# A change to a kernel

A Trainium2 kernel in raw Bass for eight cores. Each change is traced through the code before it is run; then its result is given, and at the end why.

## The inputs

From the reference program:

~~~python
kernel_name = 'mk_macaron_d1_jaxref_4096_70c49c'
~~~

The reference program's inputs, by name, type and shape, before any split over the cores:

~~~text
L0_attn_x: float32 [2, 4096, 4096]
L0_attn_Wq: float32 [4096, 4096]
L0_attn_Wk: float32 [128, 4096]
L0_attn_Wv: float32 [128, 4096]
L0_attn_Wo: float32 [4096, 4096]
L0_ffn_W_base: float32 [4096, 4096]
L0_ffn_b_base: float32 [4096]
L0_ffn_W_router: float32 [8, 4096]
L0_ffn_A: float32 [8, 16, 4096]
L0_ffn_B: float32 [8, 4096, 16]
~~~

## The kernel

This version passes the check below. Parts that the changes do not touch are left out, as marked.

~~~python
import numpy as np
import concourse.bass as bass
import concourse.mybir as mybir
from concourse.bass_utils import run_bass_kernel_spmd
from collections import deque
from contextlib import ExitStack
F32 = mybir.dt.float32
BF16 = mybir.dt.bfloat16
AX = mybir.AxisListType
ALU = mybir.AluOpType
ACT = mybir.ActivationFunctionType
D = 4096
NC = 32
H = 32
DH = 128
OWN = 1024
# ... lines 17 to 21 left out
PE, ACE, DVE, POOL, SP = "tensor", "scalar", "vector", "gpsimd", "sync"
ENGS = (SP, POOL, ACE, DVE, PE)
class Prog:
# ... lines 25 to 27 left out
    def emit(self, e, fn, waits=(), inc=True):
        self.ops[e].append((fn, tuple(t for t in waits if t is not None), e if inc else None, 1))
        if inc:
            self.cnt[e] += 1
        return (e, self.cnt[e])
    def dma(self, e, sem, out, in_, waits=()):
        self.cnt.setdefault(sem, 0)
        self.cnt[sem] += 16
        self.ops[e].append((lambda q, o=out, i=in_: q.dma_start(out=o, in_=i),
                            tuple(t for t in waits if t is not None), sem, 16))
        return (sem, self.cnt[sem])
    def drain(self, e=DVE):
        self.ops[e].append((lambda v: v.drain(), (), None, 0))
    def now(self, e):
        return (e, self.cnt[e]) if self.cnt[e] else None
def resh(ap, shape):
    names = [chr(97 + i) for i in range(len(shape))]
    return ap.rearrange("p (" + " ".join(names) + ") -> p " + " ".join(names),
                        **{n: s for n, s in zip(names, shape)})
class Region:
    def __init__(self, t, off, words):
        self.t, self.off, self.end = t, off, off + words
    def f32(self, words, shape=None):
        o = self.off
        self.off += words
        assert self.off <= self.end, (self.off, self.end)
        ap = self.t[:, o:o + words]
        return resh(ap, shape) if shape else ap
    def bf16(self, n, shape=None):
        ap = self.f32((n + 1) // 2).bitcast(BF16)
        return resh(ap, shape) if shape else ap
    def sub(self, words):
        o = self.off
        self.off += words
        assert self.off <= self.end, (self.off, self.end)
        return Region(self.t, o, words)
    def again(self):
        return Region(self.t, self.off, self.end - self.off)
def build():
    nc = bass.Bass("TRN2", target_bir_lowering=False, dynamic_dma_scratch_size=2048)
    dt = lambda n, s, d=F32, k="ExternalInput": nc.dram_tensor(n, s, d, kind=k).ap()
    xp_h = dt("xp", [12, 128, NC * 128])
    xr_h = dt("xr", [3, NC, 128, 512])
    wb_h = dt("wb", [NC, 128, D])
    wq_h = dt("wq", [NC, 128, D])
    wo_h = dt("wo", [NC, 128, D])
    wk_h = dt("wk", [128, D])
    wv_h = dt("wv", [128, D])
    wa_h = dt("wa", [128, D])
    wr_h = dt("wr", [128, NC * 8])
    bs_h = dt("bs", [128, D])
    bb_h = dt("bb", [128, NC])
# ... lines 80 to 84 left out
    out_h = dt("out", [2, NC, 128, 512], F32, "ExternalOutput")
    x1h = dt("x1h", [3, NC, 128, 512], F32, "Internal")
    x2h = dt("x2h", [2, NC, 128, 512], F32, "Internal")
    ctx = ExitStack()
    E = ctx.enter_context
    arena = E(nc.sbuf_tensor("arena", [128, AW], F32))
    PS = E(nc.psum_tensor("PS", [128, 4096], F32))
    bank = lambda b: PS[:, b * 512:(b + 1) * 512]
    bankh = lambda b: PS[:, b * 512:(b + 1) * 512].bitcast(BF16)
    pr = Prog()
    root = Region(arena, 0, AW)
    cst = root.sub(1488)
    XCR = [root.sub(8192) for _ in range(3)]
    OR = root.sub(16384)
    WR = [root.sub(2048) for _ in range(3)]
    SGR = root.sub(4096)
    KVR = root.sub(4096)
    xc = [r.again().bf16(NC * 512, (NC, 512)) for r in XCR]
    wring = [r.bf16(NC * 128, (NC, 128)) for r in WR]
    hslot = [w[:, hf * 16:hf * 16 + 16, :] for w in wring for hf in range(2)]
    stg_r = SGR.again()
    stg = [stg_r.f32(2048) for _ in range(2)]
# ... lines 107 to 117 left out
    rst = cst.f32(NC * 8)
# ... lines 119 to 122 left out
    m1 = cst.f32(4)
    m2 = cst.f32(4)
# ... lines 125 to 129 left out
    msb = [cst.f32(128) for _ in range(2)]
    o1 = OR.again()
    ring_r = o1.sub(4736)
    ring4 = [ring_r.again().f32(4096)[:, k * 1024:(k + 1) * 1024] for k in range(4)]
    ring4 += [KVR.again().f32(4096)[:, k * 1024:(k + 1) * 1024] for k in range(4)]
    ring4 += [None] * 4 + [XCR[2].again().f32(8192)[:, k * 1024:(k + 1) * 1024] for k in range(8)]
# ... lines 136 to 138 left out
    f1 = dict(ar=f_ar,
              acc1=o1.f32(1536), acc2=o1.f32(1536))
    bbr = o1.sub(2048)
    f1["bb"] = bbr.again().bf16(D)
    kt = [bbr.f32(512) for _ in range(2)]
    csb = [bbr.f32(512) for _ in range(2)]
    hwr = o1.sub(768)
    f1["hw"] = hwr.bf16(EXT)
    rhr = o1.sub(1536)
    f1["rh"] = rhr.again().f32(1536)
    tabh = [rhr.f32(512) for _ in range(2)]
    xsr = o1.sub(2048)
    f1["xs"] = [xsr.f32(512) for _ in range(4)]
    tmr = o1.sub(1024)
    csr = [tmr.f32(512) for _ in range(2)] + csb
    sqr = o1.sub(1024)
    f1["sqs"] = [sqr.again().f32(1024)[:, k * 512:(k + 1) * 512] for k in range(2)]
    vTb = [sqr.bf16(512) for _ in range(2)]
    OT = OR.again().bf16(2 * H * 512, (2, H, 512))
# ... lines 158 to 178 stand in the diff
    krb = kvr.bf16(EXT)
    vext = kvr.bf16(NKC * 130, (NKC, 130))
    tab = [[kvr.f32(512) for _ in range(2)] for _ in range(2)]
    att = XCR[2].again()
    sgb = [att.bf16(3072) for _ in range(2)]
    rt1 = [att.f32(512) for _ in range(2)]
    rt2 = [att.f32(512) for _ in range(2)]
    qrb = [att.bf16(512) for _ in range(2)]
    utm = [att.f32(128) for _ in range(8)]
    obf = [att.bf16(128) for _ in range(8)]
    usm = [att.f32(16) for _ in range(2)]
    x2v = XCR[2].again().f32(8192)
    xbuf = [KVR.again().f32(4096), x2v[:, 0:4096], x2v[:, 4096:8192], SGR.again().f32(4096)]
# ... lines 192 to 199 left out
    def load_half(src, dst, tile=None, hf=0):
        k = stg_n[0] % 2
        stg_n[0] += 1
        assert all(q[0] != k for q in stg_q)
        stg_q.append((k, pr.dma(SP, "stg%d" % k, stg[k], src, [stg_free[k]]), dst, tile, hf))
    hfree = deque()
    def cast_half(extra=None, parts=1):
        k, g, dst, tile, hf = stg_q.pop(0)
        ws = [g, extra]
        if dst is None:
            n, toks = hfree.popleft()
            dst = hslot[n]
            ws += toks
            if hf is None:
                tile["n"].append(n)
            else:
                wt_done[tile]["w"][hf] = dst
                wt_done[tile]["n"][hf] = n
        elif tile is not None and tile >= 3 and hf == 0:
            free = wt_done[tile - 3].get("end")
            assert free is not None, tile
            ws.append(free)
        s3 = resh(stg[k], (16, 128))
        n = 16 // parts
        c = None
        for j in range(parts):
            c = pr.emit(ACE, lambda a, d=dst[:, j * n:(j + 1) * n, :], s=s3[:, j * n:(j + 1) * n, :]:
                        a.activation(d, s, ACT.Copy), ws if j == 0 else [])
        stg_free[k] = c
        if hf is None:
            tile["tok"].append(c)
        elif tile is not None:
            wt_done[tile]["tok"][hf] = c
        return c
    def stage(src, dst, extra=None, parts=1):
        load_half(src, dst, None, 0)
        return cast_half(extra, parts)
    wt_n = [0]
    wt_done = {}
    def wload(src, half=None, k=None):
# ... lines 240 to 244 left out
        for hf in ((0, 1) if half is None else (half,)):
            load_half(src[:, hf * 2048:(hf + 1) * 2048], w[:, hf * 16:(hf + 1) * 16, :], k, hf)
        return k
    def hload(src):
        k = wt_n[0]
        wt_n[0] += 1
        wt_done[k] = {"tok": [None, None], "w": [None, None], "n": [None, None]}
        for hf in range(2):
            load_half(src[:, hf * 2048:(hf + 1) * 2048], None, k, hf)
        return k
    def hend(k, tok):
        d = wt_done[k]
        for n in d.get("n", (2 * (k % 3), 2 * (k % 3) + 1)):
            hfree.append((n, [tok]))
    def wcast():
        cast_half()
        cast_half()
    def wtile(src, parts=1, half=None, k=None):
        k = wload(src, half, k)
        for _ in ((0, 1) if half is None else (half,)):
            cast_half(None, parts)
        return k
    g_n = [0]
    bank_free = {}
    def kpart(wk, rhs_t, rdy=(), stop=False, chunks=range(NC), g=None, per=None):
        w = wt_done[wk]["w"]
        tk = wt_done[wk]["tok"]
        if g is None:
# ... lines 273 to 275 left out
        tok = None
        for n, c in enumerate(chunks):
            ws = []
            if n == 0:
                ws = [tk[0], bank_free.get(b)] + list(rdy)
# ... lines 281 to 285 left out
            if per is not None:
# ... lines 287 to 289 left out
    def aphase_piece(f, xct, p, rdy, lo=None):
        b = 4 + p // 2
        o = (p % 2) * 256
        tok = None
        for c in range(NC):
            ws = list(rdy) + [ar_free[p // 2]] if c == 0 else []
            tok = pr.emit(PE, lambda t, c=c, b=b, o=o, p=p: t.matmul(
                bank(b)[:, o:o + 136], xct[:, c, p * 128:(p + 1) * 128], f["ar"][:, c, :],
# ... lines 298 to 300 left out
    def rcolumn(f, t, r_tok, b6_free):
        rh = f["rh"][:, t * 512:(t + 1) * 512]
        tok = None
        for p in range(4):
            tok = pr.emit(PE, lambda q, p=p: q.matmul(
                bank(6)[:, p:p + 1], rh[0:1, p * 128:(p + 1) * 128], one1[0:1, 0:1],
                start=True, stop=True), [r_tok, b6_free, c_set] if p == 0 else [], p == 3)
        return pr.emit(ACE, lambda a: a.activation(rcol, bank(6)[:, 0:4], ACT.Copy), [tok, gt["d"]])
    def gating(f, t, a_tok, rc):
        arv = resh(PS[:, 4 * 512:6 * 512], (4, 256))
        pr.emit(DVE, lambda v: v.tensor_copy(ltm, arv[:, :, 128:136]), [a_tok])
        pr.drain()
        pr.emit(DVE, lambda v: v.reduce_max(m1, ltm, axis=AX.X))
        pr.drain()
        b8 = lambda x: x.unsqueeze(2).broadcast_to([128, 4, 8])
        pr.emit(DVE, lambda v: v.tensor_tensor(eq1, ltm, b8(m1), ALU.is_equal))
        pr.drain()
        pr.emit(DVE, lambda v: v.scalar_tensor_tensor(msk, eq1, -1e30, ltm, ALU.mult, ALU.add))
        pr.drain()
        pr.emit(DVE, lambda v: v.reduce_max(m2, msk, axis=AX.X))
        pr.drain()
        pr.emit(DVE, lambda v: v.tensor_tensor(eq2, msk, b8(m2), ALU.is_equal))
        pr.emit(DVE, lambda v: v.tensor_tensor(dm, m1, m2, ALU.subtract))
        pr.drain()
        d = pr.emit(DVE, lambda v: v.tensor_tensor(dm, dm, rcol, ALU.mult), [rc])
        pr.emit(ACE, lambda a: a.activation(p1, dm, ACT.Sigmoid, scale=2.0), [d])
        return pr.emit(ACE, lambda a: a.activation(p2, dm, ACT.Sigmoid, scale=-2.0))
    def gated(f, t, s):
        arv = resh(PS[:, 4 * 512:6 * 512], (4, 256))
# ... lines 330 to 332 left out
        pr.drain()
        pr.emit(DVE, lambda v: v.tensor_tensor(eq1, eq1, eq2, ALU.add))
        pr.drain()
        h4 = resh(hwt, (4, 8, 16))
        tok = None
        for p in range(4):
            tok = pr.emit(DVE, lambda v, p=p: v.tensor_tensor(
                h4[:, p], resh(arv[:, p, 0:128], (8, 16)),
# ... lines 341 to 343 left out
    def gtrans(f, t, tok):
# ... lines 345 to 350 left out
        hw = pr.emit(ACE, lambda a: a.activation(
            f["hw"][:, t * 512:(t + 1) * 512], bankh(4)[:, 0:512], ACT.Copy), [tp])
        ar_free[0], ar_free[1] = hw, tok
        return hw
    def bpart(f, of, t, g, hw_tok):
        return pr.emit(PE, lambda q, b=g % 4: q.matmul(
            bank(b), f["bb"][:, of * 128:(of + 1) * 128], f["hw"][:, t * 512:(t + 1) * 512],
            start=False, stop=True), [hw_tok])
    ev_n = [0]
    xs_ld = {}
    xs_free = [[] for _ in range(4)]
    st_tok = {}
    def load_xs(f, n, src, extra=()):
        k = n % 4
        xs_ld[n] = pr.dma(SP, "xs%d" % k, f["xs"][k], src, list(xs_free[k]) + list(extra))
# ... lines 366 to 372 stand in the diff
        j = n % 2
        xs = f["xs"][k]
# ... lines 375 to 381 stand in the diff
            pr.drain()
            ev = pr.emit(DVE, lambda v: v.scalar_tensor_tensor(
# ... lines 384 to 390 stand in the diff
        st = pr.dma(POOL, "st%d" % k, dst, xs, [ev])
        st_tok[(kind, of, t)] = st
        free = [st]
        s = f["sqs"][j]
        if stat == "late":
            sb = s.bitcast(BF16)
            pr.emit(ACE, lambda a: a.activation(sb[:, 0:512], xs, ACT.Copy), [ev, sqs_free[j]])
            sq = pr.emit(ACE, lambda a: a.activation(sb[:, 512:1024], xs, ACT.Square))
            late.setdefault((kind, t), []).append((sb, sq, j))
            free.append(sq)
        elif stat:
            a1 = f["acc1"][:, t * 512:(t + 1) * 512]
            a2 = f["acc2"][:, t * 512:(t + 1) * 512]
            sq = pr.emit(ACE, lambda a: a.activation(s, xs, ACT.Square), [ev, sqs_free[j]])
            p = pr.emit(POOL, lambda q: q.tensor_tensor(a1, a1, xs, ALU.add), [ev, acc_tok.get((kind, t))])
            q2 = pr.emit(POOL, lambda q: q.tensor_tensor(a2, a2, s, ALU.add), [sq])
            acc_tok[(kind, t)] = q2
            sqs_free[j] = q2
            free += [p, sq]
        xs_free[k] = free
        return ev
    late = {}
    def stat_mm(f, kind, t, n, bm_, bs_, ws=()):
        if n == 0:
            for src, b in ((f["acc1"], bm_), (f["acc2"], bs_)):
                pr.emit(PE, lambda q, b=b, s_=src[:, t * 512:(t + 1) * 512]: q.matmul(
                    bank(b), onesf, s_, start=True, stop=False), [acc_tok[(kind, t)]] + list(ws), False)
        sb, sq, j = late[(kind, t)][n]
        pr.emit(PE, lambda q: q.matmul(bank(bm_), onesb, sb[:, 0:512], start=False, stop=(n == 2)), [sq], False)
        tok = pr.emit(PE, lambda q: q.matmul(bank(bs_), onesb, sb[:, 512:1024], start=False, stop=(n == 2)))
        sqs_free[j] = tok
        return tok
    def stat_end(f, t, bm_, bs_, tok):
        a1 = f["acc1"][:, t * 512:(t + 1) * 512]
        a2 = f["acc2"][:, t * 512:(t + 1) * 512]
        pr.emit(ACE, lambda a: a.activation(a1, bank(bm_), ACT.Copy), [tok])
# ... lines 427 to 447 stand in the diff
            return hslot[self.d["n"][k]]
        def s1(self, ws=()):
            self.t1 = pr.emit(DVE, lambda v: v.tensor_tensor(self.sw[0], self.w(0), self.w(1), ALU.add),
                              self.d["tok"][0:2] + list(ws))
        def s23(self, ws=()):
            pr.drain()
            self.t2 = pr.emit(DVE, lambda v: v.tensor_tensor(self.sw[1], self.sw[0], self.w(2), ALU.subtract),
                              self.d["tok"][2:3] + list(ws))
            self.t3 = pr.emit(DVE, lambda v: v.tensor_tensor(self.w(0), self.w(2), self.w(0), ALU.subtract))
        def s4(self, ws=()):
            pr.drain()
            self.t4 = pr.emit(DVE, lambda v: v.tensor_tensor(self.sw[2], self.w(3), self.sw[1], ALU.subtract),
                              self.d["tok"][3:4] + list(ws))
    ps_n = [0]
    pt_free = [None]
    def product(w, r, ws, low=()):
        b = ps_n[0] % 6
        ps_n[0] += 1
        tok = None
        for c in range(16):
            last = c == 15 and not low
            tok = pr.emit(PE, lambda q, c=c, last=last: q.matmul(
                bank(b), w[:, c, :], r[:, c, :], start=(c == 0), stop=last),
                [bank_free.get(b)] + list(ws) if c == 0 else [], last)
# ... lines 472 to 478 stand in the diff
        lo, hi = slice(0, 16), slice(16, 32)
# ... lines 480 to 512 stand in the diff
    SLOT = (0, 1, 2, 0, 1, 2, 0, 1, 0, 3, 0, 3)
    def load_piece(i):
        k = SLOT[i]
        for hf in range(2):
            ex = [stg_free[hf]] if k == 3 else [xb_free[k]]
            xp_ld[(i, hf)] = pr.dma(SP, "xp%d%s" % (k, "ab"[hf]), xbuf[k][:, hf * 2048:(hf + 1) * 2048],
                                    xp_h[i][:, hf * 2048:(hf + 1) * 2048], ex)
    msb_free = [None, None]
# ... lines 521 to 526 left out
    def xsl(i, hf=None):
        t, p = i // 4, i % 4
        cs = slice(0, NC) if hf is None else slice(hf * 16, hf * 16 + 16)
        return xc[t][:, cs, p * 128:(p + 1) * 128]
    def piece_cast(i):
        k = SLOT[i]
        for hf in range(2):
            x = resh(xbuf[k], (NC, 128))[:, hf * 16:hf * 16 + 16, :]
            cast_tok[(i, hf)] = pr.emit(ACE, lambda a, x=x, hf=hf: a.activation(xsl(i, hf), x, ACT.Copy),
                                        [xp_ld[(i, hf)]] + ([xb_free[1], xb_free[2]] if i == 8 else []))
    def piece_mean(i):
        mm = None
# ... lines 539 to 546 left out
        pr.drain()
        k = SLOT[i]
        ctr_tok[i] = xb_free[k] = pr.emit(DVE, lambda v: v.tensor_tensor(
            xsl(i), resh(xbuf[k], (NC, 128)), msb[j].unsqueeze(1).broadcast_to([128, NC, 128]), ALU.subtract))
        if k == 3:
            stg_free[0] = stg_free[1] = ctr_tok[i]
    def piece_ag(i):
# ... lines 554 to 556 left out
        tok = None
        for c in range(NC):
            ws = [ctr_tok[i], ar_tok, ar_free[p // 2], b7_free[0]] if c == 0 else []
            pr.emit(PE, lambda q, c=c: q.matmul(
                bank(b)[:, o:o + 136], xsl(i)[:, c, :], f1["ar"][:, c, :],
# ... lines 562 to 566 left out
    def rchain(f, t, src, tok):
        rh = f["rh"][:, t * 512:(t + 1) * 512]
        ln = pr.emit(ACE, lambda a: a.activation(rh, src, ACT.Ln, bias=eps4, scale=4.0), [tok, c_set])
        return ln, pr.emit(ACE, lambda a: a.activation(rh, rh, ACT.Exp, scale=-0.5), [ln])
# ... lines 571 to 574 left out
    def gate_a(t):
        G = resh(bank(7), (4, 128))
        D4 = resh(f_dg, (4, 128))
# ... lines 578 to 580 left out
        pr.drain()
        vc = pr.emit(DVE, lambda v: v.reduce_sum(f_vc, D4, axis=AX.X))
        ln = pr.emit(ACE, lambda a: a.activation(rcol, f_vc, ACT.Ln, bias=eps4, scale=4.0 / D), [vc, gt["d"]])
        rc = pr.emit(ACE, lambda a: a.activation(rcol, rcol, ACT.Exp, scale=-0.5), [ln])
        gate["s"] = gating(f1, t, ap_tok[4 * t + 3], rc)
    def gate_b(t):
        mm = pr.emit(PE, lambda q: q.matmul(bank(6), onesf, f_dg, start=True, stop=True),
                     [gate["dg"], b6_free[0]])
        dg_free[0] = mm
        b6_free[0], rh_ok[t] = rchain(f1, t, bank(6), mm)
    def gate_c(t):
        gate["hw"] = gated(f1, t, gate["s"])
    def gate_d(t):
        hw = gtrans(f1, t, gate["hw"])
        hw_tok[t] = (ACE, max(hw[1], bb_tok[1], rh_ok[t][1]))
# ... lines 596 to 600 left out
    c_cst = pr.dma(SP, "cst", rst, wr_h)
# ... lines 602 to 607 left out
    pr.ops[POOL].append((lambda q: q.drain(), (memz,), None, 0))
    W = {}
    W[0] = wtile(wb_h[0])
# ... lines 611 to 620 left out
    pr.emit(ACE, lambda a: a.activation(f1["ar"][:, :, 128:136], resh(rst, (NC, 8)), ACT.Copy), [c_cst])
    stage(wa_h[:, 0:2048], f1["ar"][:, 0:16, 0:128])
    ar_tok = stage(wa_h[:, 2048:4096], f1["ar"][:, 16:32, 0:128])
    load_piece(4)
    piece_cast(4)
    W[1] = wtile(wb_h[1])
    load_piece(5)
    piece_cast(5)
    W[2] = wtile(wb_h[2])
# ... lines 630 to 638 left out
    def f1_k(of, t, rdy=(), per=None):
        g, tok = kpart(W[of], xc[t], rdy, per=per)
# ... lines 641 to 643 left out
        of, t, g = pend.pop(0)
        mm = bpart(f1, of, t, g, hw_tok[t] if of < 3 else None)
# ... lines 646 to 648 left out
    def first(of, t, per=None):
# ... lines 650 to 679 left out
    for _ in range(3):
# ... lines 681 to 697 left out
    for _ in range(3):
# ... lines 699 to 709 left out
    def pair_load(key, src, t, c, slot, slot_key, waits):
        rg_ld[key] = pr.dma(SP, "rg%s" % slot_key, slot, src[t, c:c + 2].rearrange("c p n -> p c n"),
                            [rg_free.get(slot_key)] + list(waits))
# ... lines 713 to 730 left out
        for _ in range(k):
# ... lines 732 to 747 left out
    def cs_load(t, j, waits=()):
        cs = csr[2 * j:2 * j + 2]
        pr.dma(SP, "cs%d" % j, cs[0], cos_h[t], [cs_free[j]] + list(waits))
        cs_ld[t] = pr.dma(SP, "cs%d" % j, cs[1], sin_h[t])
    def x1_center(k):
        for _ in range(k):
# ... lines 754 to 767 left out
    for _ in range(3):
        f1_b()
    for of in range(3, 29):
# ... lines 771 to 783 left out
    def f1_late(t, n, ws=()):
        return stat_mm(f1, "ffn", t, n, MB[t][0], MB[t][1], ws)
    def f1_last(of, t, per=None):
        g, tok = kpart(W[of], xc[t], (), per=per)
        mm = bpart(f1, of, t, g, None)
# ... lines 789 to 802 left out
    g, tok, mm = f1_last(29, 2)
    f1_lev(29, 2, g, mm)
    g, tok, mm = f1_last(30, 2, at(18, lambda: f1_late(2, 0, stat_ws)))
    f1_lev(30, 2, g, mm)
    g, tok, mm = f1_last(31, 2, at(18, lambda: f1_late(2, 1)))
    f1_lev(31, 2, g, mm)
    xdone[2] = tok
    g, tok, mm = f1_last(29, 0, at(18, lambda: f1_late(2, 2)))
# ... lines 811 to 813 left out
    g, tok, mm = f1_last(30, 0, at(18, lambda: f1_late(0, 0, stat_ws)))
    x1_center(4)
    f1_lev(30, 0, g, mm)
    g, tok, mm = f1_last(31, 0, at(18, lambda: f1_late(0, 1)))
# ... lines 818 to 820 left out
    g, tok, mm = f1_last(29, 1, at(18, lambda: f1_late(0, 2)))
# ... lines 822 to 827 left out
    g, tok, mm = f1_last(30, 1)
# ... lines 829 to 835 left out
    g, tok, mm = f1_last(31, 1, at(18, lambda: f1_late(1, 0, c2_end)))
# ... lines 837 to 847 left out
    def tables(t, j):
# ... lines 849 to 853 left out
        dst = tabh if t == 2 else tab[t]
        pr.emit(DVE, lambda v: v.tensor_tensor(dst[0], cs[0], a2, ALU.mult), [ld, evac_end, r2_tok[t]])
        cs_free[j] = tab_tok[t] = pr.emit(DVE, lambda v: v.tensor_tensor(dst[1], cs[1], a2, ALU.mult))
        pr.drain()
        return dst
    st_all = [st_tok[("ffn", 31, t)] for t in range(3)] + [st_tok[("ffn", 30, 1)], st_tok[("ffn", 29, 1)]]
    def rope(src, tb, dst, t1, t2, eng, ws, wadd=()):
# ... lines 861 to 863 left out
        if eng == DVE:
            pr.drain()
# ... lines 866 to 869 left out
    def kv_mm(t, which, per=None):
# ... lines 871 to 873 left out
        tok = None
# ... lines 875 to 930 left out
    bank_free[0] = kv_free[0]
    kv_mm(0, 0)
    v_evac(2)
    bank_free[1] = kv_free[1]
# ... lines 935 to 944 left out
    NU = 2 * H
    q_pe = {}
# ... lines 947 to 950 left out
    cmb = {}
    tp_pe = {}
    o_ev = {}
    sb_n = [0]
    sb_free = {}
# ... lines 956 to 958 left out
        h, hf = u // 2, u % 2
# ... lines 960 to 962 left out
        tok = None
# ... lines 964 to 973 left out
        q_pe[u] = tok
# ... lines 975 to 991 left out
    def score(u, k):
        hf = u % 2
# ... lines 994 to 996 left out
        tok = None
# ... lines 998 to 1006 left out
        sb_free[b] = sc_ev[(u, k)] = pr.emit(ACE, lambda a: a.activation(
            sgb[u % 2][:, k * 512:(k + 1) * 512], bank(b), ACT.Sigmoid, scale=SCALE),
            [tok, av_end.get(u - 2)])
    def av(u, p):
        hf = u % 2
        b = 5 + p % 2
        base = 2 * (p // 2)
        tok = None
        for i in range(6):
# ... lines 1016 to 1019 left out
            if i == 0:
                ws = [sc_ev[(u, 5)], cmb.get((u, p - 2)) if p >= 2 else cmb.get((u - 1, p + 2))] + kv_done
# ... lines 1022 to 1027 left out
    def combine(u, w):
        hf = u % 2
# ... lines 1030 to 1033 left out
        pr.emit(DVE, lambda v: v.reduce_sum(resh(sm[:, 0:4], (2, 2)), win, axis=AX.X), [u_pe[(u, 2 * w + 1)]])
        pr.drain()
        pr.emit(DVE, lambda v: v.reciprocal(sm[:, 4:8], sm[:, 0:4]))
        pr.drain()
        m = pr.emit(DVE, lambda v: v.tensor_tensor(sm[:, 8:12], sm[:, 4:8], a01[:, 2 * Q:2 * Q + 4], ALU.mult),
                    [t1_done.get((u - 1, w))])
        pr.drain()
        m2 = resh(sm[:, 8:12], (2, 2))
        pr.emit(DVE, lambda v: v.tensor_tensor(sm[:, 12:14].unsqueeze(2), m2[:, :, 0:1], m2[:, :, 1:2], ALU.add))
        t1 = []
        for i in range(2):
            t = pr.emit(ACE, lambda a, i=i: a.activation(
                utm[4 * w + i], bank(5 + i)[:, 0:128], ACT.Copy, scale=sm[:, 8 + 2 * i:9 + 2 * i]),
                [m, cmb.get((u - 1, 2 * w + i))])
            t1.append(t)
        t1_done[(u, w)] = t1[1]
        pr.drain()
        for i in range(2):
# ... lines 1052 to 1054 left out
            pr.emit(DVE, lambda v, U=U, t1a=t1a, t2a=t2a, i=i: v.scalar_tensor_tensor(
                t2a, U[:, 130:258], sm[:, 12 + i:13 + i], t1a, ALU.mult, ALU.add), [t1[i]])
            pr.drain()
            cmb[(u, 2 * w + i)] = pr.emit(DVE, lambda v, U=U, t2a=t2a, ob=ob, i=i: v.scalar_tensor_tensor(
                ob, U[:, 260:388], sm[:, 9 + 2 * i:10 + 2 * i], t2a, ALU.mult, ALU.add), [tp_pe.get(u - 2)])
    t1_done = {}
    def trans(u):
        h, hf = u // 2, u % 2
        tp = None
        for p in range(4):
            tp = pr.emit(PE, lambda q, p=p: q.transpose(
                bankh(7)[:, p * 128:(p + 1) * 128], obf[(u % 2) * 4 + p], idb),
                [cmb[(u, 3)], o_ev.get(u - 1), b7v[0]] if p == 0 else [], p == 3)
        tp_pe[u] = tp
        o_ev[u] = pr.emit(ACE, lambda a: a.activation(OT[:, hf, h, :], bankh(7)[:, 0:512], ACT.Copy),
                          [tp] + o_ws)
    o_ws = []
    def slot(u, filler):
        if u < NU:
            q_rope(u)
        def per(c):
            if u >= 1 and u - 1 < NU:
# ... lines 1077 to 1086 left out
            if u >= 2 and u - 2 < NU and c == 8:
                trans(u - 2)
            if u < NU and c in SC_AT:
# ... lines 1090 to 1104 left out
    kv_done = [(DVE, max(v for _, v in kv_done))]
    o_ws = kv_done + st_all + [pr.now(POOL), pr.now(ACE), pr.now(SP)]
    o_ws = [x for x in o_ws if x is not None]
    WT = {}
    wo_g = {}
    def wo_k(of, t, rdy=(), per=None, chunks=range(NC), g=None):
        return kpart(WT[of], OT[:, t], rdy, stop=True, chunks=chunks, g=g, per=per)
    for u in range(NU):
        h, hf = u // 2, u % 2
        if u == NU - 1:
# ... lines 1115 to 1117 left out
        elif h + 2 - H < 2:
            WT[h + 2 - H] = wtile(wo_h[h + 2 - H], parts=2, half=hf, k=WT.get(h + 2 - H))
        slot(u, lambda per, u=u: q_mm(u + 1, per))
    WT[1] = wtile(wo_h[1], parts=2, half=1, k=WT[1])
    WT[2] = wload(wo_h[2])
    bank_free[0] = None
    bank_free[1] = None
    u = NU - 1
    g_n[0] = 0
    def fill_a(per):
        rd = [o_ev[NU - 4], q_ev[NU - 2]]
        wo_g[(0, 0)] = kpart(WT[0], OT[:, 0], rd, stop=False, chunks=range(0, 31), g=0, per=per)
# ... lines 1130 to 1141 stand in the diff
                                              start=False, stop=True), [tok])
    mm00 = last_h(0, 0, o_ev[NU - 2])
    trans(NU - 1)
    acc_free = [att_pe, pr.now(DVE)]
    z = pr.emit(DVE, lambda v: v.memset(f2["acc1"], 0.0), [att_pe])
    z = pr.emit(DVE, lambda v: v.memset(f2["acc2"], 0.0))
    pr.ops[POOL].append((lambda q: q.drain(), (z,), None, 0))
# ... lines 1149 to 1155 stand in the diff
    xs_ld.clear()
    for k in range(4):
        xs_free[k] = [q_all]
    wpos = {ot: n for n, ot in enumerate(worder)}
    f2order = []
    def wo_load(n):
        if n < len(worder):
            of, t = worder[n]
            load_xs(f2, n, x1h[t, of])
    for n in range(4):
        wo_load(n)
    evac(f2, "wo", 0, 0, 0, mm00, x2h[0, 0])
    wo_load(4)
    g_n[0] = 2
    bank_free[2] = sb_free[2]
    bank_free[3] = sb_free[3]
    wo_first = [True]
    def wo_group(of, t):
        g, mm = wo_k(of, t, [sb_free[2], sb_free[3]] if g_n[0] < 4 else [])
        evac(f2, "wo", of, t, g, mm, x2h[t, of])
        wo_load(wpos[(of, t)] + 4)
        return mm
    up = XCR[0].again().f32(8192)
    x2s = [up[:, 4096 + k * 1024:4096 + (k + 1) * 1024] for k in range(4)]
    up2 = XCR[2].again().f32(8192)
    x2s += [up2[:, k * 1024:(k + 1) * 1024] for k in range(8)]
    upo = OR.again().f32(8192)
# ... lines 1183 to 1188 left out
    xc3 = [xc[0], xc[2]]
# ... lines 1190 to 1193 left out
    att_ws = [tp_pe[NU - 1], o_ev[NU - 1], pr.now(DVE), q_rb[NU - 1], q_all]
    def x2_slot(n):
        k = n if n < 12 else 12 + (n - 12) % 8
        return k, resh(x2s[k], (2, 512))
    def x2_load(k):
        for _ in range(k):
            n = x2_n[0]
            if n >= len(x2_seq):
                return
# ... lines 1203 to 1209 stand in the diff
            n = x2_done[0]
            t, c = x2_seq[n]
            sk, sl = x2_slot(n)
            ws = []
            if n >= 8:
                ws += [rg_free["x%d" % k] for k in range(4)]
            if n >= 16:
                ws += [rg_free["x%d" % k] for k in range(4, 12)]
            eng = POOL if n % 4 == 3 else DVE
            o = xc3[t][:, c:c + 2, :]
            mean = bank(MB2[t][0]) if eng == DVE else f2["acc1"][:, t * 512:(t + 1) * 512]
            ctr3[(t, c)] = ctr3[(t, c + 1)] = rg_free["x%d" % sk] = pr.emit(
                eng, lambda v, o=o, sl=sl, mean=mean: v.tensor_tensor(
                    o, sl, mean.unsqueeze(1).broadcast_to([128, 2, 512]), ALU.subtract),
                [rg_ld[n], bm2[t]] + ws)
            x2_done[0] += 1
            while 20 <= x2_n[0] < len(x2_seq) and x2_n[0] - 8 <= n:
                x2_load(1)
    def f2_late(t, n, ws=()):
        return stat_mm(f2, "wo", t, n, MB2[t][0], MB2[t][1], ws)
    def stat2_done(t, tok):
        bm2[t], bv2[t] = stat_end(f2, t, MB2[t][0], MB2[t][1], tok)
    g, mm = wo_k(1, 0, [sb_free[2], sb_free[3], o_ev[NU - 2]])
    mm01 = last_h(1, 1, o_ev[NU - 1])
    hend(WT[0], mm01)
    cast_half()
    cast_half()
    WOP[0].load(2)
    WOP[0].load(3)
    evac(f2, "wo", 0, 1, 1, mm01, x2h[1, 0])
    wo_load(5)
    evac(f2, "wo", 1, 0, g, mm, x2h[0, 1])
    wo_load(6)
    hend(WT[1], wo_group(1, 1))
    cast_half()
    cast_half()
# ... lines 1246 to 1261 stand in the diff
        nxt = WOP[n + 1] if n + 1 < len(WOP) else None
        nn = WOP[n + 2] if n + 2 < len(WOP) else None
        def cast_a():
            cast_half()
            cast_half()
            if nxt is not None:
                nxt.load(2)
                nxt.load(3)
            else:
                WT[28] = hload(wo_h[28])
        def cast_b():
            cast_half()
            cast_half()
            if nn is not None:
                nn.load(0)
                nn.load(1)
            elif nxt is not None:
# ... lines 1279 to 1304 stand in the diff
    def wo_last(of, t, per=None):
        g, mm = wo_k(of, t, (), per=per)
        return g, mm
    def wo_lev(of, t, g, mm):
        evac(f2, "wo", of, t, g, mm, x2h[t, of], "late")
        wo_load(wpos[(of, t)] + 4)
    g, mm = wo_last(29, 0)
    wo_lev(29, 0, g, mm)
    g, mm = wo_last(30, 0, at(18, lambda: f2_late(0, 0, b2_ws)))
    wo_lev(30, 0, g, mm)
    g, mm = wo_last(31, 0, at(18, lambda: f2_late(0, 1)))
    wo_lev(31, 0, g, mm)
    o0_done = mm
    x2_load(8)
    g, mm = wo_last(29, 1, at(18, lambda: f2_late(0, 2)))
    hend(WT[29], mm)
# ... lines 1321 to 1324 left out
    WF[1] = hload(wb_h[1])
    g, mm = wo_last(30, 1, at(18, lambda: f2_late(1, 0, b2_ws)))
    hend(WT[30], mm)
    x2_center(5)
    wo_lev(30, 1, g, mm)
    wcast()
    WF[2] = hload(wb_h[2])
    g, mm = wo_last(31, 1, at(18, lambda: f2_late(1, 1)))
    o1_done = mm
    hend(WT[31], mm)
# ... lines 1335 to 1341 stand in the diff
    def rchain2(t):
        rh = f2["rh"][:, t * 512:(t + 1) * 512]
        a2 = f2["acc2"][:, t * 512:(t + 1) * 512]
        ln = pr.emit(ACE, lambda a: a.activation(rh, a2, ACT.Ln, bias=eps4, scale=4.0), [bv2[t]])
# ... lines 1346 to 1352 stand in the diff
        if n < len(forder):
            of, t = forder[n]
            load_xs(f2, base_n + n, x2h[t, of], [st_tok[("wo", of, t)]])
    for n in range(4):
        f2_load(n)
    pend2 = []
    def f2_k(of, t, chase=False, per=None):
        g, tok = None, None
        if chase:
            w = wt_done[WF[of]]["w"]
            tk = wt_done[WF[of]]["tok"]
# ... lines 1364 to 1366 left out
            for c in range(NC):
                ws = [ctr3[(t, c)]]
                if c == 0:
                    ws += [tk[0], bank_free.get(b)]
                if c == 16:
                    ws += [tk[1]]
                tok = pr.emit(PE, lambda q, c=c, b=b: q.matmul(
                    bank(b), w[c // 16][:, c % 16, :], xc3[t][:, c, :], start=(c == 0), stop=False), ws, c == NC - 1)
                if per is not None:
                    per(c)
        else:
            g, tok = kpart(WF[of], xc3[t], per=per)
        pend2.append((of, t, g))
        return tok
    def f2_b():
        of, t, g = pend2.pop(0)
        mm = bpart(f2, of, t, g, hw2[t] if of < 3 else None)
        evac(f2, "ffn", of, t, g, mm, out_h[t, of], stat=False)
        f2_load(fpos[(of, t)] + 4)
        return mm
# ... lines 1387 to 1392 stand in the diff
        at_ = aphase_piece(f2, xc3[0], p, [ar2_tok])
    f2_k(1, 0)
    rc2 = rcolumn(f2, 0, r0, None)
    b6_free[0] = rc2
    g2 = gated(f2, 0, gating(f2, 0, at_, rc2))
    x2_center(6)
    f2_k(2, 0)
    hw2[0] = gtrans(f2, 0, g2)
    r1 = rchain2(1)
    x2_center(7)
    FP = [Pair(wb_h, o, sw_f2) for o in range(4, 32, 2)]
    hend(WF[0], f2_k(0, 1, True))
    wcast()
    FP[0].load(0)
    FP[0].load(1)
    for _ in range(3):
# ... lines 1409 to 1417 stand in the diff
    g2 = gated(f2, 1, gating(f2, 1, at_, rc2))
    ar_end = at_
    hend(WF[1], f2_k(1, 1))
    cast_half()
# ... lines 1422 to 1429 stand in the diff
    FP[1].load(0)
    FP[1].load(1)
    hw2[1] = gtrans(f2, 1, g2)
    FP[0].s1([ar_end, r1])
    f2_k(3, 0)
    pend2.insert(0, pend2.pop())
# ... lines 1436 to 1451 stand in the diff
        def cast_a():
            if nxt is not None:
                cast_half()
                cast_half()
                nxt.load(2)
                nxt.load(3)
        def cast_b():
            if nxt is not None:
                cast_half()
                cast_half()
            if nn is not None:
                nn.load(0)
                nn.load(1)
        def low(k, o=p.o):
            lw = (f2["bb"][:, o * 128:(o + 1) * 128], f2["bb"][:, (o + 1) * 128:(o + 2) * 128],
# ... lines 1467 to 1474 stand in the diff
        def mk(e):
            def run(eng):
                seen = {}
                for fn, waits, sem, by in pr.ops[e]:
                    for (we, wv) in waits:
                        if we == e and e in (PE, DVE):
                            continue
                        if wv > 0 and seen.get(we, -1) < wv:
# ... lines 1483 to 1485 left out
                    if sem is not None:
                        ins.then_inc(sems[sem], by)
                if e == POOL:
# ... lines 1489 to 1492 left out
        block.gpsimd(mk(POOL))
        block.scalar(mk(ACE))
# ... lines 1495 to 1509 left out
def kernel(L0_attn_x, L0_attn_Wq, L0_attn_Wk, L0_attn_Wv, L0_attn_Wo,
           L0_ffn_W_base, L0_ffn_b_base, L0_ffn_W_router, L0_ffn_A, L0_ffn_B):
    x = np.asarray(L0_attn_x, np.float32)
    B, S, _ = x.shape
    f = lambda a: np.asarray(a, np.float32)
    wr = f(L0_ffn_W_router)
    shared = dict(
        wb=_tiles(f(L0_ffn_W_base)),
        wq=_tiles(f(L0_attn_Wq)),
        wo=_tiles(f(L0_attn_Wo)),
# ... lines 1520 to 1524 left out
        bb=np.ascontiguousarray(f(L0_ffn_b_base).reshape(NC, 128).T),
# ... lines 1526 to 1530 left out
    for c in range(8):
        b, qc = c // 4, c % 4
        q0 = qc * OWN
        lo, hi = q0 - 256, q0 + OWN + 256
        xe = np.zeros((EXT, D), np.float32)
        slo, shi = max(0, lo), min(S, hi)
        xe[slo - lo:shi - lo] = x[b, slo:shi]
        perm = np.concatenate([np.arange(256, 1280), np.arange(0, 256), np.arange(1280, 1536)])
        xs = xe[perm]
        pos = np.clip(np.arange(lo, hi), 0, S - 1)[perm]
        cos, sin = _rope_tables(pos)
        s2 = np.empty((DH, EXT), np.float32)
        s2[0:64] = -sin.T[0:64]
        s2[64:128] = sin.T[64:128]
        p0 = (lo + np.arange(NKC) * 128)
# ... lines 1546 to 1555 left out
        m.update(
            xp=np.ascontiguousarray(xs.reshape(12, 128, NC, 128).transpose(0, 3, 2, 1)).reshape(12, 128, NC * 128),
            xr=np.ascontiguousarray(xs.reshape(3, 512, NC, 128).transpose(0, 2, 3, 1)),
            cosx=np.ascontiguousarray(cos.T.reshape(128, 3, 512).transpose(1, 0, 2)),
# ... lines 1560 to 1562 left out
        in_maps.append(m)
    res = run_bass_kernel_spmd(nc, in_maps, core_ids=list(range(8)))
    out = np.empty((B, S, D), np.float32)
    for c in range(8):
        b, qc = c // 4, c % 4
        o = np.asarray(res.results[c]["out"]).reshape(2, D, 512)
        out[b, qc * OWN:qc * OWN + 512, :] = o[0].T
        out[b, qc * OWN + 512:(qc + 1) * OWN, :] = o[1].T
    ctx.close()
    return out
~~~

## The check

Each version is built for the chip and then run in the instruction-level simulator with its race detector on. The run must end, and the outputs must be finite and agree with the reference within bounds. A version can fail by a data race, a semaphore race, a deadlock, NaN or inf, wrong values, a read of memory that it has not written, or a refusal by the build. The simulator fills memory that was never written with NaN and refuses most reads of bytes that still belong to an earlier tile.

## Change 1, to the kernel above

~~~diff
--- before.py
+++ after.py
@@ -158,21 +158,22 @@
     ring2 = [OR.again().f32(8192)[:, k * 512:(k + 1) * 512] for k in range(16)]
     x1r = XCR[1].again()
     f2 = dict(ar=x1r.bf16(NC * 136, (NC, 136)), bb=x1r.bf16(D),
-              xs=[x1r.f32(512) for _ in range(4)], hw=x1r.bf16(OWN))
+              xs=[x1r.f32(512) for _ in range(4)], hwf=x1r.f32(512))
+    f2["hw"] = f2["hwf"].bitcast(BF16)
     tmp2 = x1r.f32(1024)
     kv2 = KVR.again()
     f2.update(acc1=kv2.f32(1024), acc2=kv2.f32(1024), sqs=[kv2.f32(512) for _ in range(2)],
               rh=kv2.f32(1024))
     xt_wo = [XCR[k].again().bf16(NC * 512, (2, 16, 512))[:, j] for k in (0, 2) for j in range(2)]
     xt_f2 = [OR.again().bf16(2 * NC * 512, (4, 16, 512))[:, j] for j in range(4)]
-    w_ar = XCR[1].again().sub(2176)
-    sw_ar = [w_ar.bf16(2048, (16, 128)) for _ in range(2)]
     w_bb = XCR[1].again()
     w_bb.off += 2176
-    sw_wo = sw_ar + [w_bb.bf16(2048, (16, 128))]
-    pt_wo = [w_bb.f32(512) for _ in range(2)] + [tmp2[:, 0:512]]
+    sw_wo = [w_bb.bf16(2048, (16, 128)) for _ in range(2)] + [f2["rh"].bitcast(BF16).rearrange(
+        "p (a b) -> p a b", a=16)]
+    pt_wo = [tmp2[:, 0:512], tmp2[:, 512:1024], f2["hwf"]]
+    w_ar = XCR[1].again().sub(2176)
     w_ac = KVR.again()
-    sw_f2 = sw_ar + [w_ac.bf16(2048, (16, 128))]
+    sw_f2 = [w_ar.bf16(2048, (16, 128)), w_ac.bf16(2048, (16, 128)), w_ar.bf16(2048, (16, 128))]
     pt_f2 = [w_ac.f32(512) for _ in range(2)] + [f2["sqs"][0]]
     bbd = tmp2.bitcast(BF16)
     kvr = KVR.again()
@@ -366,7 +367,7 @@
     acc_tok = {}
     tmp_free = [None, None]
     sqs_free = [None, None]
-    def evac(f, kind, of, t, g, mm, dst, stat=True, b=None, add=None):
+    def evac(f, kind, of, t, g, mm, dst, stat=True, b=None, add=None, aw=None):
         n = ev_n[0]
         ev_n[0] += 1
         k = n % 4
@@ -375,7 +376,7 @@
         b = g % 4 if b is None else b
         if kind == "ffn":
             if add is not None:
-                pr.emit(DVE, lambda v: v.tensor_tensor(bank(b), bank(b), add, ALU.add), [mm])
+                pr.emit(DVE, lambda v: v.tensor_tensor(bank(b), bank(b), add, ALU.add), [mm, aw])
                 pr.drain()
             pr.emit(DVE, lambda v: v.tensor_tensor(
                 bank(b), bank(b), f["rh"][:, t * 512:(t + 1) * 512], ALU.mult), [mm, xs_ld[n]])
@@ -384,7 +385,7 @@
                 xs, bank(b), bh[:, of:of + 1], xs, ALU.add, ALU.add))
         else:
             if add is not None:
-                pr.emit(DVE, lambda v: v.tensor_tensor(xs, xs, add, ALU.add), [xs_ld[n]])
+                pr.emit(DVE, lambda v: v.tensor_tensor(xs, xs, add, ALU.add), [xs_ld[n], aw])
                 pr.drain()
             ev = pr.emit(DVE, lambda v: v.tensor_tensor(xs, bank(b), xs, ALU.add), [mm, xs_ld[n]])
         bank_free[b] = ev
@@ -427,21 +428,23 @@
         m = pr.emit(ACE, lambda a: a.activation(a2, bank(bm_), ACT.Square))
         v = pr.emit(DVE, lambda v: v.tensor_tensor(a2, bank(bs_), a2, ALU.subtract), [m])
         return m, v
-    def tsums(T, X, j, ws=(), t3=None):
+    def tsums(T, X, j, ws=(), ks=(0, 1, 2, 3)):
         a, b = slice(4 * j, 4 * j + 4), slice(16 + 4 * j, 20 + 4 * j)
         B11, B12, B21, B22 = X[0][:, a], X[1][:, a], X[0][:, b], X[1][:, b]
-        e3 = DVE if t3 is None else t3
-        n3 = pr.emit(e3, lambda v: v.tensor_tensor(T[2][:, a], B22, B12, ALU.subtract), ws)
-        pr.emit(DVE, lambda v: v.tensor_tensor(T[0][:, a], B12, B11, ALU.subtract), ws)
-        pr.drain()
-        pr.emit(DVE, lambda v: v.tensor_tensor(T[1][:, a], B22, T[0][:, a], ALU.subtract))
-        pr.drain()
-        return pr.emit(DVE, lambda v: v.tensor_tensor(T[3][:, a], B21, T[1][:, a], ALU.subtract)), n3
+        T1, T2, T3, T4 = [t[:, a] for t in T]
+        tok = None
+        for k in ks:
+            o, p, q = ((T1, B12, B11), (T2, B22, T1), (T3, B22, B12), (T4, B21, T2))[k]
+            if k == 1:
+                pr.drain()
+            tok = pr.emit(DVE, lambda v, o=o, p=p, q=q: v.tensor_tensor(o, p, q, ALU.subtract), ws)
+        return tok
     class Pair:
         def __init__(self, src, o, sw):
             self.o, self.sw = o, sw
             self.q = [src[o + 1][:, 0:2048], src[o + 1][:, 2048:4096], src[o][:, 0:2048], src[o][:, 2048:4096]]
             self.d = {"n": [], "tok": []}
+            self.m3 = None
         def load(self, k):
             load_half(self.q[k], None, self.d, None)
         def w(self, k):
@@ -472,7 +475,7 @@
         for lw, lr in low:
             tok = pr.emit(PE, lambda q, lw=lw, lr=lr: q.matmul(bank(b), lw, lr, start=False, stop=True))
         return b, tok
-    def pair(p, X, T, pt, ev, low=None, nxt=None, casts=(None, None), ws=()):
+    def pair(p, X, T, pt, ev, low=None, nxt=None, casts=(None, None), t_tok=None):
         low = low or (lambda k: [])
         d = p.d
         s1, u2, u3 = pt
@@ -480,33 +483,35 @@
         def add(o, b, m, x, ws=()):
             bank_free[b] = pr.emit(DVE, lambda v: v.tensor_tensor(o, bank(b), x, ALU.add), [m] + list(ws))
             pr.drain()
-        b1, m1 = product(p.w(2), X[0][:, lo], [d["tok"][2]] + list(ws))
+        b1, m1 = product(p.w(2), X[0][:, lo], [d["tok"][2]])
         hfree.append((d["n"][2], [m1, p.t3]))
         c1 = bank_free[b1] = pr.emit(ACE, lambda a: a.activation(s1, bank(b1), ACT.Copy), [m1, pt_free[0]])
         casts[0]()
-        b6, m6 = product(p.sw[1], T[1], [p.t2])
-        add(u2, b6, m6, s1, [c1])
+        b2, m2 = product(p.w(3), X[0][:, hi], [d["tok"][3]], low(0))
+        p.s4([p.m3])
+        hfree.append((d["n"][3], [m2, p.t4]))
+        ev(p.o, 0, b2, m2, s1, c1)
+        b6, m6 = product(p.sw[1], T[1], [p.t2, t_tok])
+        add(u2, b6, m6, s1)
+        pt_free[0] = bank_free[b6]
         b5, m5 = product(p.sw[0], T[0], [p.t1], low(2))
         if nxt is not None:
             nxt.s1([m5])
+        casts[1]()
         b7, m7 = product(p.w(0), T[2], [p.t3])
         hfree.append((d["n"][0], [m7]))
         add(u3, b7, m7, u2)
         add(u2, b5, m5, u2)
-        b2, m2 = product(p.w(3), X[0][:, hi], [d["tok"][3]], low(0))
-        hfree.append((d["n"][3], [m2, p.t4]))
         ev(p.o + 1, 1, b5, m5, u3)
-        casts[1]()
-        if nxt is not None:
-            nxt.s23([m6])
         b4, m4 = product(p.w(1), T[3], [], low(1))
         hfree.append((d["n"][1], [m4]))
-        pt_free[0] = ev(p.o, 0, b2, m2, s1)
+        if nxt is not None:
+            nxt.s23([m6, p.t4])
+        ev(p.o + 1, 0, b4, m4, u3)
         b3, m3 = product(p.sw[2], X[1][:, hi], [p.t4], low(3))
-        ev(p.o + 1, 0, b4, m4, u3)
         ev(p.o, 1, b3, m3, u2)
         if nxt is not None:
-            nxt.s4([m3])
+            nxt.m3 = m3
         return m3
     xp_ld = {}
     xb_free = [None] * 4
@@ -1130,12 +1135,19 @@
     slot(u, fill_a)
     wcast()
     WOP = [Pair(wo_h, o, sw_wo) for o in range(3, 27, 2)]
-    WOP[0].load(0)
-    WOP[0].load(1)
+    pr.emit(ACE, lambda a: a.activation(f2["ar"][:, :, 128:136], resh(rst, (NC, 8)), ACT.Copy), [q_pe[NU - 1]])
+    load_half(wa_h[:, 0:2048], f2["ar"][:, 0:16, 0:128])
+    load_half(wa_h[:, 2048:4096], f2["ar"][:, 16:32, 0:128])
+    for j in range(2):
+        tsums(xt_wo, [OT[:, 0], OT[:, 1]], j, [q_pe[NU - 1], o_ev[NU - 4]], (0, 1))
     def fill_b(per):
         rd = [o_ev[NU - 3], q_ev[NU - 1]]
         wo_g[(0, 1)] = kpart(WT[0], OT[:, 1], rd, stop=False, chunks=range(0, 31), g=1, per=per)
     slot(NU, fill_b)
+    cast_half(q_pe[NU - 1])
+    ar2_tok = cast_half()
+    WOP[0].load(0)
+    WOP[0].load(1)
     att_pe = av_end[NU - 1]
     def last_h(t, g, tok):
         return pr.emit(PE, lambda q: q.matmul(bank(g), wring[WT[0] % 3][:, 31, :], OT[:, t, 31, :],
@@ -1149,7 +1161,7 @@
     sqs_free[0] = sqs_free[1] = z
     q_all = q_pe[NU - 1]
     worder = [(of, t) for of in range(3) for t in range(2)]
-    worder += [x for o in range(3, 27, 2) for x in ((o + 1, 1), (o, 0), (o + 1, 0), (o, 1))]
+    worder += [x for o in range(3, 27, 2) for x in ((o, 0), (o + 1, 1), (o + 1, 0), (o, 1))]
     worder += [(of, t) for of in (27, 28) for t in range(2)]
     worder += [(of, t) for t in range(2) for of in range(29, 32)]
     ev_n[0] = 0
@@ -1203,7 +1215,7 @@
             t, c = x2_seq[n]
             sk, sl = x2_slot(n)
             pair_load(n, x2h, t, c, sl, "x%d" % sk, [st_tok[("wo", c, t)], st_tok[("wo", c + 1, t)]] +
-                      (sw_end[0:1] if n < 12 else [o0_done]))
+                      ([w_end] if n < 12 else [o0_done]))
             x2_n[0] += 1
     def x2_center(k):
         for _ in range(k):
@@ -1246,16 +1258,17 @@
     WOP[1].load(0)
     WOP[1].load(1)
     xo = [OT[:, 0], OT[:, 1]]
-    for j in range(3):
-        tsums(xt_wo, xo, j, att_ws)
+    tsums(xt_wo, xo, 2, att_ws)
+    tsums(xt_wo, xo, 3, [o_ev[NU - 1]], (0, 1))
+    WOP[0].s1()
     wo_group(2, 0)
-    WOP[0].s1([z])
     WOP[0].s23()
-    tsums(xt_wo, xo, 3, [o_ev[NU - 1]])
+    for j in (0, 1, 3):
+        t_tok = tsums(xt_wo, xo, j, att_ws, (2, 3))
     hend(WT[2], wo_group(2, 1))
-    WOP[0].s4()
-    def ev_wo(of, t, b, mm, add):
-        tok = evac(f2, "wo", of, t, None, mm, x2h[t, of], True, b, add)
+    bank_free[4], bank_free[5] = sb_free[4], cmb[(NU - 1, 3)]
+    def ev_wo(of, t, b, mm, add, aw=None):
+        tok = evac(f2, "wo", of, t, None, mm, x2h[t, of], True, b, add, aw)
         wo_load(wpos[(of, t)] + 4)
         return tok
     for n, p in enumerate(WOP):
@@ -1279,26 +1292,15 @@
                 WT[27] = hload(wo_h[27])
             else:
                 WT[29] = hload(wo_h[29])
-        w_end = pair(p, xo, xt_wo, pt_wo, ev_wo, None, nxt, (cast_a, cast_b),
-                     [sb_free[4], pr.now(DVE), pr.now(ACE)] if n < 2 else [])
-    sw_end = [w_end, pr.now(DVE)]
+        w_end = pair(p, xo, xt_wo, pt_wo, ev_wo, None, nxt, (cast_a, cast_b), t_tok)
     for of in (27, 28):
         wcast()
-        if of == 27:
-            x2_load(12)
-            pr.emit(ACE, lambda a: a.activation(f2["ar"][:, :, 128:136], resh(rst, (NC, 8)), ACT.Copy), sw_end)
-            dst, src = f2["ar"][:, :, 0:128], wa_h
-        else:
-            dst, src = resh(f2["bb"], (NC, 128)), bs_h
-        for hf in range(2):
-            load_half(src[:, hf * 2048:(hf + 1) * 2048], dst[:, hf * 16:hf * 16 + 16])
+        WT[of + 3] = hload(wo_h[of + 3])
+        x2_load(2)
         wo_group(of, 0)
-        cast_half(sw_end[0])
-        bb2_tok = cast_half()
-        if of == 27:
-            ar2_tok = bb2_tok
-        WT[of + 3] = hload(wo_h[of + 3])
+        x2_load(2)
         hend(WT[of], wo_group(of, 1))
+        x2_load(2)
     wcast()
     WF = {0: hload(wb_h[0])}
     b2_ws = [bank_free[4], bank_free[5], cmb[(NU - 1, 2)], cmb[(NU - 1, 3)], o_ev[NU - 1]]
@@ -1335,7 +1337,8 @@
     x2_center(5)
     wo_lev(31, 1, g, mm)
     wcast()
-    WF[3] = hload(wb_h[3])
+    for hf in range(2):
+        load_half(bs_h[:, hf * 2048:(hf + 1) * 2048], resh(f2["bb"], (NC, 128))[:, hf * 16:hf * 16 + 16])
     x2_center(3)
     hw2 = {}
     rh_tok = {}
@@ -1346,7 +1349,7 @@
         rh_tok[t] = pr.emit(ACE, lambda a: a.activation(rh, rh, ACT.Exp, scale=-0.5), [ln])
         return rh_tok[t]
     forder = [(0, 0), (1, 0), (2, 0), (3, 0), (0, 1), (1, 1), (2, 1), (3, 1)]
-    forder += [x for o in range(4, 32, 2) for x in ((o + 1, 1), (o, 0), (o + 1, 0), (o, 1))]
+    forder += [x for o in range(4, 32, 2) for x in ((o, 0), (o + 1, 1), (o + 1, 0), (o, 1))]
     fpos = {ot: n for n, ot in enumerate(forder)}
     base_n = ev_n[0]
     def f2_load(n):
@@ -1387,6 +1390,9 @@
     f2_k(0, 0, True, at(18, lambda: f2_late(1, 2)))
     stat2_done(1, box["tok"])
     r0 = rchain2(0)
+    cast_half(w_end)
+    bb2_tok = cast_half()
+    WF[3] = hload(wb_h[3])
     x2_center(3)
     ar_free[0], ar_free[1] = bv2[0], bv2[1]
     for p in range(4):
@@ -1409,9 +1415,7 @@
         f2_b()
     x_all = [ctr3[(t, c)] for t in range(2) for c in range(NC)]
     x_all = [(e, max(v for q, v in x_all if q == e)) for e in (DVE, POOL)] + [o1_done]
-    t3_tok = None
-    for j in range(2):
-        _, t3_tok = tsums(xt_f2, xc3, j, x_all, POOL)
+    tsums(xt_f2, xc3, 0, x_all)
     for p in range(4):
         at_ = aphase_piece(f2, xc3[1], p, [])
     rc2 = rcolumn(f2, 1, r1, b6_free[0])
@@ -1422,8 +1426,8 @@
     cast_half()
     FP[0].load(2)
     FP[0].load(3)
-    for j in range(2, 4):
-        _, t3_tok = tsums(xt_f2, xc3, j, x_all, POOL)
+    for j in range(1, 4):
+        t_tok = tsums(xt_f2, xc3, j)
     hend(WF[2], f2_k(2, 1))
     cast_half()
     cast_half()
@@ -1436,16 +1440,16 @@
     for _ in range(4):
         f2_b()
     FP[0].s23()
-    FP[0].s4()
     b4 = resh(f2["bb"], (16, 256))
     pr.emit(DVE, lambda v: v.tensor_tensor(
         resh(bbd, (16, 128)), b4[:, :, 0:128], b4[:, :, 128:256], ALU.subtract), [bb2_tok])
     hend(WF[3], f2_k(3, 1))
     f2_b()
-    def ev_f2(of, t, b, mm, add):
-        tok = evac(f2, "ffn", of, t, None, mm, out_h[t, of], False, b, add)
+    def ev_f2(of, t, b, mm, add, aw=None):
+        tok = evac(f2, "ffn", of, t, None, mm, out_h[t, of], False, b, add, aw)
         f2_load(fpos[(of, t)] + 4)
         return tok
+    bank_free[4] = bank_free[5] = hw2[1]
     for n, p in enumerate(FP):
         nxt = FP[n + 1] if n + 1 < len(FP) else None
         nn = FP[n + 2] if n + 2 < len(FP) else None
@@ -1467,8 +1471,7 @@
                   f2["bb"][:, (o + 1) * 128:(o + 2) * 128], bbd[:, o * 64:(o + 2) * 64])[k]
             t = k // 2
             return [(lw, f2["hw"][:, t * 512:(t + 1) * 512])]
-        pair(p, xc3, xt_f2, pt_f2, ev_f2, low, nxt, (cast_a, cast_b),
-             [hw2[1], t3_tok, pr.now(DVE)] if n < 2 else [])
+        pair(p, xc3, xt_f2, pt_f2, ev_f2, low, nxt, (cast_a, cast_b), t_tok)
     sems = {s: E(nc.semaphore("s_" + s)) for s in pr.cnt}
     finals = [("st%d" % k, pr.cnt["st%d" % k]) for k in range(4)]
     with nc.Block() as block:
~~~

### Trace

**Step 1. The hunks in order.**
- Layout: `hwf` replaces the `hw` allocation and `hw` becomes its bitcast. `sw_wo`, `pt_wo` and `sw_f2` move.
- `evac`: gains `aw`, added to the wait lists.
- `tsums`: all on DVE, steps chosen by `ks`, one drain, at k == 1.
- `Pair`: gains `m3`.
- `pair`: product order is now P1, P2, P6, P5, P7, P4, P3. `s4` runs inside, `t_tok` is waited at P6, and `pt_free` moves.
- Before `fill_b`: the `ar` build is started and T1/T2 are formed for j = 0, 1; the casts of the `wa_h` halves into `ar` come after `slot(NU, fill_b)`.
- `worder`/`forder`: reordered. `x2_load` waits `w_end`.
- Wo start: sums are split and `bank_free[4]`, `[5]` are set.
- 27/28 loop: router loads removed, `x2_load(2)` six times.
- `bs_h` staging moves before `WF[3]`.
- f2 start: tsums all on DVE, `FP[0].s4()` removed, banks 4/5 wait `hw2[1]`.

**Step 2. Layout in words.** In XCR[1], `ar` is 0..2176, `bb` 2176..4224, `xs` 4224..6272, `hwf` 6272..6784 and `tmp2` 6784..7808, within 8192. `sw_wo[0]` and `[1]` fill exactly `bb`. `sw_wo[2]` is `rh`, KVR 3072..4096, with 2048 bf16 seen as 16 × 128. `sw_f2` is ar 0..1024, acc1, ar 1024..2048. Shapes fit.

**Step 3. Does the early `ar` build overwrite live data?** XCR[1] held xc[1]. The ACE emit waits `[q_pe[NU - 1]]` and the casts follow `cast_half(q_pe[NU - 1])`. With `sw_wo` no longer in `ar`, the router matrix survives the wo phase. The staging queue is empty after `wcast()`, takes two `wa_h` halves and gives them back before `WOP[0].load(0)`, unless the left-out part of `slot` stages something.

**Step 4. Early T1/T2.** They write XCR[0], whose xc[0] was last read by Q matmuls. The wait list `[q_pe[NU - 1], o_ev[NU - 4]]` covers that. The chunks read are 0..7 and 16..23; `o_ev[60]` is head 30, so both halves are written. T3/T4 lie in XCR[2], the attention scratch, and are formed only with `att_ws`. For j = 3 the reads reach head 31 and wait `o_ev[NU - 1]`.

**Step 5. `pair` algebra.** A11 = w(2), A12 = w(3), A21 = w(0), A22 = w(1). P1 goes to s1; C11 = P2 + s1; u2 = P6 + s1; u3 = P7 + u2; u2 += P5; C22 = P5 + u3; C21 = P4 + u3; C12 = P3 + u2. T4 is B21 − T2, so P4 is added. The evac order (o,0), (o+1,1), (o+1,0), (o,1) equals the new `worder` and `forder`, so each `xs` holds the matching residual.

**Step 6. Slots.** At pair entry 2 half slots are free. n[2] is returned (3) and cast_a takes 2 (1). n[3] is returned (2) and cast_b takes 2 (0). n[0] and n[1] bring it back to 2. The deque is never empty at a pop. `nxt.s1` needs w(0), w(1) from cast_a, and `nxt.s23` needs w(2) from cast_b; both come first.

**Step 7. Reuse of sw and pt.** `nxt.s1([m5])` guards sw[0], `nxt.s23([m6, p.t4])` sw[1], and `p.s4([p.m3])` sw[2] with the previous m3. s1 is written by ACE after `pt_free[0]`, the DVE add that follows the C11 evac, so both readers are done. The evac's read of s1 waits `aw` = c1. The first m3 is None and is filtered out.

**Step 8. PSUM.** Wo products use banks 0,1,2,3,4,5,0 first. Bank 4 waits `sb_free[4]`. Bank 5 waits `cmb[(NU-1,3)]`, later on DVE than cmb 2, which itself waits the ACE read of bank 5. After 84 products f2 starts again at bank 0. Banks 4/5 wait `hw2[1]`, whose transpose followed the DVE `tok` reading both.

**Step 9. acc1 as `sw_f2[1]`.** Could POOL centering still be reading acc1 when s23 writes it? The first f2 tsums waits `x_all`, which holds the POOL maximum, and DVE issues s23 after it. acc2's ACE reader is waited by `FP[0].s1([ar_end, r1])`.

**Step 10. bb and x2.** The `bb` cast waits `w_end`, the last reader of sw_wo. `hw2[0]` is a later ACE token than `bb2_tok`, so bpart is covered. bbd is first read in low(3), whose product waits p.t4, later on DVE than the bbd write. The x2 count is 2·3·2 = 12, as before, and XCR[0]/XCR[2] are protected by `w_end`.

**Step 11. Drains inside `tsums`.** For ks = (0,1,2,3), DVE receives: T1; drain; T2 = B22 − T1; T3 = B22 − B12; T4 = B21 − T2. T4 reads the `T2` bytes with no drain after T2's write, because `if k == 1: pr.drain()` is the only one. Could a semaphore order it? `mk` skips waits where `we == e and e in (PE, DVE)`, and `ws` holds no token for T2 anyway. The removed text had a drain between T2 and T4.

**Step 12. Which calls meet it?** The ks = (0,1) calls end at T2. The (2,3) calls for j = 0, 1, 3 come after the drain in `WOP[0].s23()`, so they are ordered. `tsums(xt_wo, xo, 2, att_ws)` runs all four, with T2 columns 8..12 read two instructions after their write. The f2 calls for j = 0..3 do likewise. On silicon, the Trainium skill's VectorE page says a same-engine read after write is unsafe without synchronisation, though one intervening DVE op removed the measured staleness; T3 is such an op. That makes stale values on the chip unlikely. It names no completion guarantee for a race detector, and it calls the DRAIN gap no visibility fence. The kernel's other printed chain of this shape, t2, t3, then t4 reading sw[1], keeps `pr.drain()` in `s4` despite t3 in between.

**Step 13. Weighing.** Algebra, slots, banks and buffer reuse close on printed lines. What stays open is the T2-to-T4 read after write on DVE, met first in the j = 2 wo call and on every schedule. No drain or counted wait orders it, so a detector that wants explicit order would report a race there. The remaining doubt is whether the intervening T3 is accepted as enough. The forecast is a data race.

Verdict before the run: it fails with a data race (chance of passing: 42 in 100).

### Result

The version failed with a data race.

~~~text
RaceCondition: Single-core race (core 0)
READ(arena) without proper synchronization with prior op WRITE(arena) which is DVE instruction #1572, but this READ is only synchronized with DVE instructions through #1571.
Prior Instruction I-8704 : DVE TensorTensor out=[dt.bfloat16@arena_set+15264:[[113568, 128], [1, 2048]]] in=[dt.bfloat16@arena_set+80800:[[113568, 128], [1, 2048]], dt.bfloat16@arena_set+7072:[[113568, 128], [1, 2048]]] op=AluOpType.subtract  update:S[s_vector]++1
Current Instruction I-8706 : DVE TensorTensor out=[dt.bfloat16@arena_set+48032:[[113568, 128], [1, 2048]]] in=[dt.bfloat16@arena_set+64416:[[113568, 128], [1, 2048]], dt.bfloat16@arena_set+15264:[[113568, 128], [1, 2048]]] op=AluOpType.subtract  update:S[s_vector]++1
~~~

## Trying a fix

Step 11 found the missing drain, and step 12 the first call. Start `15264` in instruction I-8704 is `T[1][:, 8:12]`, so j = 2. I-8706 reads it for T4 and is ordered only through #1571, while the write is #1572. A drain at k == 3 covers the wo call and all f2 calls.

~~~diff
--- before.py
+++ after.py
@@ -436,5 +436,5 @@
         for k in ks:
             o, p, q = ((T1, B12, B11), (T2, B22, T1), (T3, B22, B12), (T4, B21, T2))[k]
-            if k == 1:
+            if k in (1, 3):
                 pr.drain()
             tok = pr.emit(DVE, lambda v, o=o, p=p, q=q: v.tensor_tensor(o, p, q, ALU.subtract), ws)
~~~

Every T2 read in `tsums` now follows a drain: T4 in the j = 2 wo call and in the four f2 calls. The (2, 3) calls gain a harmless drain. No token, semaphore count, slot or buffer changes, so a deadlock from the patch is unlikely. The main risk is a later fault in the reordered `pair`, in the reuse of `rh` or acc1, or in the x2 loads, which the first race hid; their printed waits appear to close. Chance of passing: 79 in 100.

The patched version passed the check.

The run confirms that the drain at k == 3 closes the reported race; no further fault showed, though the patched version was not run on a chip. It cures the fault in the four-sum calls and keeps the whole change. In the (2, 3) calls for j = 0, 1, 3 it orders more than needed, since T2 was already drained. What it gives up is T4 following T3 without a drain. No other printed place needs mending.

## Why change 1 failed

The deciding rule comes from the message: an intervening instruction does not synchronize a DVE read with an earlier DVE write. Before the change, `tsums` protected T4's read with its own `pr.drain()`. The Trainium skill's PSUM page says that an explicit drain waits until the engine is fully idle.

With T3 in between, harm on a chip is unsettled and perhaps absent, since the staleness measured on trn2 went away with one intervening DVE operation; that is a measurement, not a guarantee.

The trace in hindsight. The forecast was right, and steps 11 and 12 decided it. Step 8's "whose transpose followed the DVE `tok`" rests on left-out lines of `gtrans`, and step 3 leaves the staging inside `slot` open in the same way. The result settles step 13's doubt: for this checker T3 in between is not enough. The patched version's pass fits the closures in steps 2 to 10, without testing any of them alone.

To carry over. When a chain of DVE sums is rewritten as a loop with conditional drains, list every read of an earlier result and check that an explicit drain or counted wait stands between write and read, even where another instruction intervenes.
